# A change to a kernel

A Trainium2 kernel in raw Bass. Each change is traced through the code before it is run; then its result is given, and at the end why.

## The inputs

The reference program's inputs, by name, type and shape:

~~~text
x: float32 [6250, 128]
src: int32 [200000]
dst: int32 [200000]
edge_type_200: int32 [200000]
L0_gnn_emb_rel: float32 [200, 128]
L0_gnn_loop_weight: float32 [128, 128]
L0_gnn_attn_fc_w: float32 [128, 384]
L0_gnn_attn_fc2_w: float32 [1, 128]
L1_gnn_rel_embed: float32 [200, 128]
L1_gnn_W_r1: float32 [128, 128]
L1_gnn_W_sl1: float32 [128, 128]
L1_gnn_W_el1: float32 [128, 128]
L1_gnn_W_r2: float32 [128, 128]
L1_gnn_W_sl2: float32 [128, 128]
L1_gnn_W_el2: float32 [128, 128]
~~~

## The kernel

This version passes the check below. Parts that the changes do not touch are left out, as marked.

~~~python
from contextlib import ExitStack, contextmanager
import concourse.bass as bass
from concourse import mybir
F32 = mybir.dt.float32
BF16 = mybir.dt.bfloat16
I32 = mybir.dt.int32
I16 = mybir.dt.int16
ALU = mybir.AluOpType
ACT = mybir.ActivationFunctionType
AX = mybir.AxisListType.X
P = 128
N, D, R, E = 6250, 128, 200, 200000
R2 = R - P
TN = 125
NT = N // TN
PAIRS = NT // 2
C = 33
HC = C // 2
WIN = C * P
GRAN = 32
EP = 125
EW = E // EP
NS = EW // GRAN
HW = 132
CUTS = ((0, 112), (112, EP))
G = 5
KG = N // G
TG = TN // G
GC = 2
GW = GC * P // GRAN
GB = 128
NGB = -(-KG // GB)
KGP = NGB * GB
HI = NT
CW = G * HI
GROUPS = (4, 4, 4, 4, 3, 3, 3)
JB = max(GROUPS)
BT = len(GROUPS)
GROUP_AT = [sum(GROUPS[:j_]) for j_ in range(BT)]
BCH = JB * GC
HGR = 32
NHG = KGP // HGR
HNODES = HGR * G
XP = 25
NXP = NT // XP
QB = 4
QK = 4
QW = WIN // (QB * QK)
WMG = 3
NWM = C // WMG
ACC_AT = (0, 9, 19, C - 1)
NAC = len(ACC_AT)
BIG = 1e30
SHIFT = 128.0
NBK = 2
RD = 4
HS = HI + 2
HH = HS // 2
RD_WORDS = HH * TN
ND3 = 3 * D
SLOPE = (1.0 / 8.0 + 1.0 / 3.0) / 2.0
EPS = 1e-5
NBMAX = -(-E // WIN)
PADW = -(-(NBMAX * WIN) // P) - E // P + 1
PAD = P * PADW
NODST = 16383.0
GRP = 4
NG = -(-C // GRP)
TGRP = 8
NTG = -(-C // TGRP)
L0_LINKS = 37
GT = 4
NGR = -(-NT // GT)
HOTS = 26
NU = 4
SLEN = 3 * NU
STRETCH, DONE_U = {}, [0] * NGR
# ... lines 78 to 88 left out
STRETCHES = list(STRETCH)
HELD, HELD_AT, HELD_TO = [], {}, {}
for key_ in STRETCHES:
    g_, u_, e_ = STRETCH[key_]
    for i_ in range(-(-(e_ - u_) // NU)):
        HELD_AT[key_ + (i_,)] = len(HELD)
        HELD.append((key_, g_, u_ + i_ * NU, min(u_ + i_ * NU + NU, e_)))
    HELD_TO[key_] = len(HELD)
def tiles_of(g):
    return range(GT * g, min(GT * g + GT, NT))
PIECES, GROUP_TO = [], []
# ... lines 100 to 104 left out
LOWER = len(PIECES)
# ... lines 106 to 109 left out
SEQ = {}
# ... lines 111 to 121 left out
        for b_ in range(NGB):
# ... lines 123 to 131 left out
    def __init__(self, eng, sem, passed):
        self.passed = passed
        self.eng, self.sem, self.base, self.count = eng, sem, 0, 0
    def link(self, ins):
        ins.then_inc(self.sem, 1)
        self.count += 1
        self.eng.wait_ge(self.sem, self.base + self.count)
    def link_alone(self, ins):
        self.link(ins)
        self.eng.nop().then_inc(self.passed, 1)
    @contextmanager
    def turns(self, turn, each, turns):
        outer = self.base + self.count
        self.base, self.count = outer + turn * each, 0
        yield
        assert self.count == each, (self.count, each)
        self.base, self.count = outer + turns * each, 0
def build(nc, x, src, dst, etype, emb_rel, loop_w, fc_w, fc2_w, rel_emb, W_r, W_sl, W_el, out):
    ctx = ExitStack()
    with ctx:
        def sb(name, shape, dt=F32):
            return ctx.enter_context(nc.sbuf_tensor(name, shape, dt))
        def sem(name):
            return ctx.enter_context(nc.semaphore(name))
        def dram(name, shape, dt):
            return nc.dram_tensor(name, shape, dt, kind="Internal").ap()
# ... lines 158 to 166 left out
        AW = 46928
        arena = sb("arena", [P, AW])
        at_ = [0]
        def here(word):
            at_[0] = word
        def carve(shape, dt=F32):
            n = 1
            for d_ in shape[1:]:
                n *= d_
            size = n
            n = n if dt in (F32, I32) else -(-n // 2)
            v_ = arena[:, at_[0]:at_[0] + n]
            at_[0] += n
            assert at_[0] <= AW, at_[0]
            if dt != F32:
                v_ = v_.bitcast(dt)[:, 0:size]
            names = "abcd"[:len(shape) - 1]
            if len(names) > 1:
                v_ = v_.rearrange("p (%s) -> p %s" % (" ".join(names), " ".join(names)), **dict(zip(names[1:], shape[2:])))
            return v_
        hs0 = carve([P, NT, ND3], BF16)
        acc = carve([P, NT, D])
        ROWS_AT = at_[0]
        rows = carve([P, 2, C, HW])
        TOH_AT = at_[0]
        toh = carve([P, C, R], BF16)
        HOTB_AT = at_[0]
# ... lines 194 to 198 left out
        LIST_AT = at_[0]
# ... lines 200 to 203 left out
        AT_AT = at_[0]
        AT = carve([P, HI, TN], BF16)
        OHM_AT = at_[0]
# ... lines 207 to 227 left out
        IDX_AT = 16000 - 2 * KGP
        SRC_AT = at_[0]
        srcl = carve([P, EW], I32)
        REC_AT = at_[0]
        etl = carve([P, EW], I32)
        d16s = carve([P, EW], I16)
        e16s = carve([P, EW], I16)
        assert at_[0] <= 16000
        here(REC_AT)
        recs = carve([P, NS, 2 * GRAN])
        assert at_[0] <= REC_AT + 3200
        here(IDX_AT)
        idx = carve([P, KGP, 2 * GC], BF16)
        here(AT_AT)
        lo = carve([P, EW])
        q_i = lo.bitcast(I32)
        qf = carve([P, EW])
        off = carve([P, EW])
        here(1536)
        recw = carve([P, NGB, GW, 2 * GRAN])
        recc = carve([P, 2, 2, GW * GRAN])
        assert at_[0] <= 8200
        here(LIST_AT)
        xin = carve([P, NT, D])
        assert at_[0] <= AT_AT
        here(HOTB_AT)
        viol = carve([P, EW])
        here(TOH_AT)
        prod = carve([P, XP, D])
# ... lines 257 to 274 left out
        hb = carve([P, 2, GT * TN])
# ... lines 276 to 296 left out
        FS = sb("FS", [P, C])
        LS = sb("LS", [P, C])
# ... lines 299 to 304 left out
        M = sb("M", [P, C])
# ... lines 306 to 309 left out
        XY = sb("XY", [1, 2, P])
# ... lines 311 to 331 left out
        wall = sb("wall", [P, 2, ND3])
# ... lines 333 to 344 left out
        bank01 = [ctx.enter_context(nc.psum_tensor(f"bank{i}", [P, 512], F32)) for i in range(2)]
        pair = [ctx.enter_context(nc.psum_tensor(f"pair{i}", [P, 1024], F32)) for i in range(NBK)]
        bank67 = [ctx.enter_context(nc.psum_tensor(f"bank{i}", [P, 512], F32)) for i in (6, 7)]
        bank = bank01 + [pair[i][:, 512 * j:512 * (j + 1)] for i in range(NBK) for j in range(2)] + bank67
# ... lines 349 to 353 left out
        S = {}
        spare = ("u_done th_ready th_ps cf_ready cf_ps z_ready w_ready wm acc_c fin pb ev oh hotT_ready hot_ready ct_done cte at_stored "
                 "dr_stored ld_dr dr_summed ld_wide self_used self_ps xT xTc relT_ps relT_c relW_ps relW_used deg_ps var recc_ready "
                 "recs_ready st_rec gath0 gath1 ld_w0 ld_w1 ld_xt0 ld_xt1 ld_xt2 x1_ready hT hTc nm h0 h1 r1 res_set hs_ready pd "
                 "sum_read half_done ring0 ring1 ring2 ring3 ring4 h_ready var2 rs2 o_ready").split()
        def s(name):
            if name not in S:
                S[name] = s(spare.pop()) if name.startswith("g_") else sem(name)
            return S[name]
        def seq(*key):
            return SEQ[key]
        def slot(n):
            return bank[2 + 2 * (n % NBK)]
        def half(n):
            return bank[3 + 2 * (n % NBK)]
        def group_of(n, gi):
            return bank[2 + 2 * (n % NBK) + gi // 2][:, gi % 2 * CW:(gi % 2 + 1) * CW]
        def groups_of(n, w):
            two = pair[n % NBK]
            if w == 4:
                return two[:, :].rearrange("p (b f) -> p b f", b=2)[:, :, 0:2 * CW].rearrange("p b (d h) -> p h b d", h=HI)
            return two[:, 0:2 * CW].rearrange("p (d h) -> p h d", h=HI), two[:, 512:512 + CW].rearrange("p (d h) -> p h d", h=HI)
        def per_tile(flat, n):
            return flat.rearrange("p (t d) -> p t d", t=n)
        block = ctx.enter_context(nc.Block())
        def sp_shared(sp):
# ... lines 380 to 390 left out
            for a, b in CUTS:
                sp.dma_start(srcl[a:b], src.rearrange("(p e) -> p e", p=EP)[a:b]).then_inc(s("ld_src"), 16)
            sp.wait_ge(s("cnt_ready"), 1)
            sp.dma_start(starts[0:KGP].rearrange("(h j) -> h j", j=HGR), pf[0:NHG, 0:HGR]).then_inc(s("st_stored"), 16)
# ... lines 395 to 413 left out
        ROWS_STORED = 16 * 2 * NXP
        def sp_fast(sp):
            def load_sources(t, first):
                sp.dma_start(srcw[:, t % 2, :], src[bass.ds(first, WIN)].rearrange("(p c) -> p c", c=C)).then_inc(s("ld_s%d" % (t % 2)), 16)
            def window(t):
                return sp.value_load(plan_i[0:1, t:t + 1], min_val=0, max_val=E - WIN)
            def load_lists(t, first):
                if t >= 2:
                    sp.wait_ge(s("u_done"), t - 1)
                if t >= 2:
                    load_sources(t, first)
                for a, w in ((dst, dstw), (etype, etw)):
                    sp.dma_start(w[:, t % 2, :], a[bass.ds(first, WIN)].rearrange("(p c) -> p c", c=C)).then_inc(s("ld_w%d" % (t % 2)), 16)
                sp.dma_start(xt[0:TN, t % 3, :], x[t * TN:(t + 1) * TN]).then_inc(s("ld_xt%d" % (t % 3)), 16)
            def load_wide(t, first):
                if t >= 1:
                    sp.wait_ge(s("pb"), seq("dr", t - 1, QK - 1) + 1)
                for a, w in ((d16, dB), (e16, eB)):
                    sp.dma_start(w[:], a[bass.ds(first, WIN)].partition_broadcast(P)).then_inc(s("ld_wide"), 16)
            def reshape_terms(t):
                sp.wait_ge(s("ev"), seq("dr", t, QK - 1) + 1)
                for b in range(QB):
                    sp.dma_start(drs[t % 2, :, b * QK * QW:(b + 1) * QK * QW], drow[GRAN * b:GRAN * b + 3].rearrange("p k w -> p (k w)"))\
                        .then_inc(s("dr_stored"), 16)
                sp.wait_ge(s("dr_stored"), 16 * QB * (t + 1))
                if t >= 1:
                    sp.wait_ge(s("dr_summed"), t)
                sp.dma_start(drw[:], drs[t % 2].rearrange("j (p c) -> p j c", c=C)).then_inc(s("ld_dr"), 16)
            def store_counts(t):
                sp.wait_ge(s("ev"), seq("cnt", t, BT - 1) + 1)
                if t + 2 < NT:
                    sp.wait_ge(s("wm"), NWM * (t + 1) + 1)
                sp.dma_start(counts[t][:, 2 * TN:HS * TN], AT[:, :, :].rearrange("p h d -> p (h d)")).then_inc(s("at_stored"), 16)
                sp.wait_ge(s("ev"), seq("turned", t) + 1)
                sp.dma_start(counts[t][:, 0:2 * TN], ctb[:, t % 2, :, :].rearrange("p h d -> p (h d)")).then_inc(s("at_stored"), 16)
            def store_x1(t):
                sp.wait_ge(s("x1_ready"), t + 1)
                sp.dma_start(x1d[t * TN:(t + 1) * TN], yr[0:TN, t % 2, :]).then_inc(s("x1_stored"), 16)
            def load_held(t, k, i):
                if (t, k, i) not in HELD_AT:
                    return
                n = HELD_AT[t, k, i]
                key, g, u0, u1 = HELD[n]
                if n >= 2:
                    sp.wait_ge(s("held_done"), n - 1)
                sp.wait_ge(s("at_stored"), 32 * GT * (g + 1))
                sp.dma_start(held[:, n % 2, 0:GT * (u1 - u0) * TN].rearrange("p (t f) -> p t f", t=GT),
                             counts[GT * g:GT * g + GT, :, u0 * TN:u1 * TN].rearrange("t p f -> p t f")).then_inc(s("held%d" % (n % 2)), 16)
            def load_piece(m):
                k, j, u0, u1 = PIECES[m]
                tiles = tiles_of(j) if k == 0 else range(j, j + 1)
                sp.wait_ge(s("at_stored"), 32 * (tiles[-1] + 1))
                if m >= RD:
                    sp.wait_ge(s("piece_done"), m - RD + 1)
                sp.dma_start(ring[:, m % RD, 0:len(tiles) * (u1 - u0) * TN].rearrange("p (t f) -> p t f", t=len(tiles)),
                             counts[tiles[0]:tiles[-1] + 1, :, u0 * TN:u1 * TN].rearrange("t p f -> p t f"))\
                    .then_inc(s("ring%d" % (m % RD)), 16)
# ... lines 471 to 480 left out
            reshape_terms(0)
            sp.wait_ge(s("recs_ready"), 1)
            for a, b in CUTS:
                sp.dma_start(rec[0:E // GRAN].rearrange("(p j) r -> p j r", p=EP)[a:b], recs[a:b]).then_inc(s("st_rec"), 16)
            for t in range(NT):
                if t + 2 < NT:
                    f2 = window(t + 2)
                    load_lists(t + 2, f2)
                load_held(t, 0, 1)
                if t + 2 < NT:
                    load_wide(t + 2, f2)
                load_held(t, 0, 2)
                if t + 1 < NT:
                    reshape_terms(t + 1)
                else:
                    for m in range(RD):
                        load_piece(m)
                load_held(t, 1, 0)
                load_held(t, 1, 1)
                if t < NT - 1:
                    store_x1(t)
# ... lines 502 to 559 left out
        def act_evac(act, n, o, i):
            act.wait_ge(s("pb"), n + 1)
            act.activation(o, i, ACT.Copy).then_inc(s("ev"), 1)
        def act_fast(act):
            def terms(t):
                if t >= 1:
                    act.wait_ge(s("dr_stored"), 16 * QB * t)
                for k in range(QK):
                    n = seq("dr", t, k)
                    act_evac(act, n, drow[0:99, k, :], slot(n)[0:99, 0:QW])
            def types_in(t):
                n = seq("types", t)
                act_evac(act, n, ctd[0:TN, :], slot(n)[0:TN, 0:R])
            def types(t):
                n = seq("turned", t)
                b_ = slot(n)
                act.wait_ge(s("pb"), n + 1)
                if t >= 2:
                    act.wait_ge(s("at_stored"), 32 * (t - 1))
                    act.wait_ge(s("acc_c"), NAC * (t - 1))
                act.activation(ctb[:, t % 2, 0, :], b_[:, 0:TN], ACT.Copy)
                act.activation(ctb[0:R2, t % 2, 1, :], b_[0:R2, P:P + TN], ACT.Copy).then_inc(s("ev"), 1)
            def batch(t, j):
                if j == 0 and t >= 1:
                    act.wait_ge(s("at_stored"), 32 * t)
                n = seq("cnt", t, j)
                d0, w = GROUP_AT[j] * G, GROUPS[j]
                if w == 4:
                    act_evac(act, n, AT[:, :, d0:d0 + w * G].rearrange("p h (b d) -> p h b d", b=2), groups_of(n, w))
                else:
                    two, one = groups_of(n, w)
                    act.wait_ge(s("pb"), n + 1)
                    act.activation(AT[:, :, d0:d0 + 2 * G], two, ACT.Copy)
                    act.activation(AT[:, :, d0 + 2 * G:d0 + 3 * G], one, ACT.Copy).then_inc(s("ev"), 1)
            def self_in(t):
                act.wait_ge(s("xT"), t + 1)
                act.activation(nT[:, 0, 0:TN], bank[1][:, 0:TN], ACT.Copy).then_inc(s("xTc"), 1)
            def roots(t):
                act.wait_ge(s("var"), t + 1)
                act.activation(nv[0:TN, 1, :], nv[0:TN, 0, :], ACT.Sqrt).then_inc(s("rs1"), 1)
            def node_t(t):
                n = seq("node", t)
                act.wait_ge(s("hT"), t + 1)
                act.activation(nT[:, 1, 0:TN], slot(n)[:, 0:TN], ACT.Copy).then_inc(s("hTc"), 1)
            def node_a(k, t):
                n = k * NT + t
                b_ = half(seq("node", t)) if k == 0 else bank[2 + n % 2]
                act.wait_ge(s("nm"), n + 1)
                if k == 0:
                    act.activation(hs0[0:TN, t, 0:D], b_[0:TN, 2 * D:ND3], ACT.Copy).then_inc(s("h0"), 1)
                else:
                    act.activation(hs1[0:TN, t, 0:D], b_[0:TN, 2 * D:ND3], ACT.Copy, scale=norm[0:TN, t:t + 1]).then_inc(s("h0"), 1)
                if n >= 2:
                    act.wait_ge(s("res_set"), n - 1)
                w = rstd if k == 0 else niso
                act.activation(slt[0:TN, n % 2, :], b_[0:TN, D:2 * D], ACT.Copy, scale=w[0:TN, t:t + 1]).then_inc(s("h0"), 1)
            def node_b(k, t):
                n = k * NT + t
                act.wait_ge(s("r1"), n + 1)
                act.activation(hs[k][0:TN, t, D:2 * D], tmp[0:TN, n % 2, :], ACT.Copy).then_inc(s("h1"), 1)
            def own_turned(t):
                n = seq("node", t)
                act.wait_ge(s("pb"), n + 1)
                act.activation(acc[:, t, 0:TN], slot(n)[:, P:P + TN], ACT.Copy).then_inc(s("ev"), 1)
            def load_x1(t):
                if t >= 3:
                    act.wait_ge(s("x1_used"), t - 2)
                act.dma_start(xt[0:TN, t % 3, :], x1d[t * TN:(t + 1) * TN]).then_inc(s("ld_x1%d" % (t % 3)), 16)
            def store_out(t):
                act.wait_ge(s("o_ready"), t + 1)
                act.dma_start(out[t * TN:(t + 1) * TN], yo[0:TN, t % 4, :]).then_inc(s("out%d" % (t % 4)), 16)
# ... lines 631 to 636 left out
            for t in range(NT):
# ... lines 638 to 645 left out
                for c in range(C):
# ... lines 647 to 651 left out
                    if c % WMG == WMG - 1:
                        r.then_inc(s("wm"), 1)
                if t + 1 < NT:
                    terms(t + 1)
# ... lines 656 to 697 left out
        def pe_shared(pe):
            pe.wait_ge(s("ld_att"), 16 * 5)
            pe.matmul(bank[0][:, 0:ND3], w2[:, 0:1].broadcast_to([P, P]), wfc[:], start=True, stop=True).then_inc(s("vb_ps"), 1)
            pe.matmul(bank[1][:, 0:1], wfc[:, D:2 * D], w2[:, 0:1], start=True, stop=True).then_inc(s("vd_ps"), 1)
            pe.wait_ge(s("hist_ready"), 1)
# ... lines 703 to 710 left out
        def pe_fast(pe):
            pe.wait_ge(s("consts"), 2)
            pe.wait_ge(s("ld_wgt"), 16 * 8)
            def self_in(t):
                pe.wait_ge(s("ld_xt%d" % (t % 3)), 16 * (t // 3 + 1))
                if t >= 1:
                    pe.wait_ge(s("self_used"), t)
                pe.transpose(bank[1][:, 0:TN], xt[0:TN, t % 3, :], ident[0:TN, 0:TN]).then_inc(s("xT"), 1)
            def self_out(t):
                pe.wait_ge(s("xTc"), t + 1)
                pe.matmul(bank[1][0:TN, P:P + D + 1], nT[:, 0, 0:TN], wlp[:, 0:D + 1], start=True, stop=True).then_inc(s("self_ps"), 1)
            def before(n):
                if n >= NBK:
                    pe.wait_ge(s("ev"), n - NBK + 1)
                return slot(n)
            def terms(t):
                pe.wait_ge(s("hotT_ready"), t + 1)
                for k in range(QK):
                    n = seq("dr", t, k)
                    b_ = before(n)
                    for b in range(QB):
                        o = b_[GRAN * b:GRAN * b + 3, 0:QW]
                        cs = slice((b * QK + k) * QW, (b * QK + k + 1) * QW)
                        pe.matmul(o, Zd[0:TN, t % 2, 0:3], hotT[0:TN, cs], start=True, stop=False)
                        pe.matmul(o, Zr[:, 0, 0:3], tohT0[:, cs], start=False, stop=False)
                        r = pe.matmul(o, Zr[0:R2, 1, 0:3], tohT1[0:R2, cs], start=False, stop=True)
                    r.then_inc(s("pb"), 1)
            def types_in(t):
                n = seq("types", t)
                b_ = before(n)
                pe.wait_ge(s("hot_ready"), t + 1)
                for c in range(C):
                    r = pe.matmul(b_[0:TN, 0:R], hotb[:, c, 0:TN], toh[:, c, :], start=(c == 0), stop=(c == C - 1))
                r.then_inc(s("pb"), 1)
            def types(t):
                n = seq("turned", t)
                b_ = before(n)
                pe.wait_ge(s("ev"), seq("types", t) + 1)
                pe.matmul(b_[:, 0:TN], ctd[0:TN, 0:P], identb[0:TN, 0:TN], start=True, stop=True)
                pe.matmul(b_[0:R2, P:P + TN], ctd[0:TN, P:R], identb[0:TN, 0:TN], start=True, stop=True).then_inc(s("pb"), 1)
            def degree(t):
                pe.wait_ge(s("ev"), seq("turned", t) + 1)
                o = sums[0:TN, D + 2:D + 3]
                pe.matmul(o, ctb[:, t % 2, 0, :], onesb[:, 0:1], start=True, stop=False)
                pe.matmul(o, ctb[0:R2, t % 2, 1, :], onesb[0:R2, 0:1], start=False, stop=True)
            def batch(t, j):
                pe.wait_ge(s("oh"), BT * t + j + 1)
                sl = (BT * t + j) % 2
                n = seq("cnt", t, j)
                before(n)
                for gi in range(GROUPS[j]):
                    for c in range(GC):
                        r = pe.matmul(group_of(n, gi), ohl[:, sl, gi * GC + c, :], ohm[:, sl, gi * GC + c, :],
                                      start=(c == 0), stop=(c == GC - 1))
                r.then_inc(s("pb"), 1)
            def unit(o, moving, u, start, stop):
                for j in range(3):
                    js = slice(j * D, (j + 1) * D)
                    if u < 2:
                        n_ = (P, R2)[u]
                        w = relW[0:n_, 0, u, js]
                    else:
                        n_ = TN
                        w = hs0[0:TN, u - 2, js]
                    r = pe.matmul(o, w, moving[0:n_], start=start and j == 0, stop=stop and j == 2)
                return r
            def stretch(t, k, i):
                if (t, k, i) not in HELD_AT:
                    return
                n = HELD_AT[t, k, i]
                key, g, u0, u1 = HELD[n]
                m = STRETCHES.index(key)
                if i == 0 and m >= 1:
                    pe.wait_ge(s("st_read"), m)
                if u1 > 2:
                    pe.wait_ge(s("hs_ready"), u1 - 2)
                pe.wait_ge(s("held%d" % (n % 2)), 16 * (n // 2 + 1))
                part = held[:, n % 2, 0:GT * (u1 - u0) * TN].rearrange("p (t u d) -> p t u d", t=GT, d=TN)
                for u in range(u0, u1):
                    r = unit(per_tile(bank[6][:, 0:GT * TN], GT), part[:, :, u - u0, :], u, u == STRETCH[key][1], u == STRETCH[key][2] - 1)
                r.then_inc(s("held_done"), 1)
            def x1_in(t):
                pe.wait_ge(s("x1_ready"), t + 1)
                b_ = before(seq("node", t))
                pe.transpose(b_[:, 0:TN], yr[0:TN, t % 2, :], ident[0:TN, 0:TN]).then_inc(s("hT"), 1)
            def x1_node(t):
                pe.wait_ge(s("hTc"), t + 1)
                pe.matmul(half(seq("node", t))[0:TN, 0:ND3], nT[:, 1, 0:TN], wall[:, 0, :], start=True, stop=True).then_inc(s("nm"), 1)
            def own_turned(t):
                pe.wait_ge(s("res_set"), t + 1)
                pe.transpose(slot(seq("node", t))[:, P:P + TN], agg2[0:TN, t % 2, :], ident[0:TN, 0:TN]).then_inc(s("pb"), 1)
            pe.transpose(bank[2][:, 0:P], relr[:, 0, :], ident[:])
            pe.transpose(bank[2][:, P:R], relr[0:R2, 1, :], ident[0:R2, 0:R2]).then_inc(s("relT_ps"), 1)
# ... lines 804 to 806 left out
            for k in range(2):
                pe.matmul(bank[4 + k][:, 0:D], relT[:, 0:P], wall[:, k, 2 * D:ND3], start=True, stop=True)
                pe.matmul(bank[4 + k][0:R2, D:2 * D], relT[:, P:R], wall[:, k, 2 * D:ND3], start=True, stop=True).then_inc(s("relW_ps"), 1)
            pe.wait_ge(s("relW_used"), 1)
            terms(0)
            types_in(0)
            types(0)
            for t in range(NT):
# ... lines 815 to 828 left out
                if t >= 1:
                    pe.wait_ge(s("fin"), t)
                pe.wait_ge(s("wm"), NWM * t + 1)
                degree(t)
                for c in range(C):
                    if c % WMG == 0:
                        pe.wait_ge(s("wm"), NWM * t + c // WMG + 1)
                    r = pe.matmul(sums[0:TN, 0:D + 2], hot[:, c % HOTS, :], rows[:, q, c, 0:D + 2], start=(c == 0), stop=(c == C - 1))
                    if c in ACC_AT:
                        r.then_inc(s("acc_c"), 1)
                if t + 1 < NT:
                    terms(t + 1)
                stretch(t, 0, 1)
                stretch(t, 0, 2)
                if t == 0:
                    types_in(1)
                    types(1)
                    for b in range(NGB):
                        n = seq("idx", b)
                        pe.wait_ge(s("recc_ready"), b + 1)
                        b_ = before(n)
                        for m in range(2 * GC):
                            r = pe.transpose(b_[:, m * P:(m + 1) * P], recc[:, b % 2, m // GC, (m % GC) * P:(m % GC + 1) * P], ident[:])
                        r.then_inc(s("pb"), 1)
                    for j in range(BT):
                        batch(0, j)
                else:
                    for j in range(3):
                        batch(t, j)
                    if t + 1 < NT:
                        types_in(t + 1)
                    batch(t, 3)
                    if t + 1 < NT:
                        types(t + 1)
                    stretch(t, 1, 0)
                    for j in range(4, BT):
                        batch(t, j)
                x1_in(t)
                stretch(t, 1, 1)
                x1_node(t)
                stretch(t, 1, 2)
            def node_m(t):
                n = NT + t
                if t % GT == 0:
                    pe.wait_ge(s("h_ready"), t // GT + 1)
                if t >= 2:
                    pe.wait_ge(s("r1"), n - 1)
                    pe.wait_ge(s("h0"), 2 * (n - 1))
                pe.matmul(bank[2 + n % 2][0:TN, 0:ND3], hb[:, t // GT % 2, t % GT * TN:t % GT * TN + TN], wall[:, 1, :], start=True, stop=True)\
                    .then_inc(s("nm"), 1)
            pe.wait_ge(s("self_used"), NT)
            pe.wait_ge(s("st_read"), len(STRETCHES))
            for m in range(LOWER):
                k, g, u0, u1 = PIECES[m]
                w = len(tiles_of(g))
                o = per_tile(bank[(1, 6)[g % 2]][:, 0:w * TN], w)
                if u0 == DONE_U[g] and g >= 2:
                    pe.wait_ge(s("sum_read"), g - 1)
                pe.wait_ge(s("ring%d" % (m % RD)), 16 * (m // RD + 1))
                part = ring[:, m % RD, 0:w * (u1 - u0) * TN].rearrange("p (t u d) -> p t u d", t=w, d=TN)
                for u in range(u0, u1):
                    if u == HS - 1 and g == 0:
                        pe.wait_ge(s("hs_ready"), NT)
                    r = unit(o, part[:, :, u - u0, :], u, u == DONE_U[g], u == HS - 1)
                r.then_inc(s("piece_done"), 1)
                if u1 == HS and g == 0:
                    own_turned(NT - 1)
                if u1 == HS and g >= 1:
                    if g == 1:
                        pe.wait_ge(s("ev"), len(SEQ))
                    for t in tiles_of(g - 1):
                        node_m(t)
            AMID = {6 + 4 * j_: t_ for j_, t_ in enumerate(tiles_of(NGR - 1))}
            for m in range(LOWER, len(PIECES)):
                k, t, u0, u1 = PIECES[m]
                o = bank[4 + t % 2][0:TN, 0:ND3]
                if u0 == 0 and t >= 2:
                    pe.wait_ge(s("sum_read"), NGR + t - 1)
                pe.wait_ge(s("ring%d" % (m % RD)), 16 * (m // RD + 1))
                part = ring[:, m % RD, 0:(u1 - u0) * TN].rearrange("p (u d) -> p u d", d=TN)
                for u in range(u0, u1):
                    if t == 0 and u in AMID:
                        node_m(AMID[u])
                    if t == 0 and u >= 2:
# ... lines 913 to 919 left out
        def dve_shared(v, link):
# ... lines 921 to 963 left out
            v.tensor_tensor(olt[0:EP, :, 0:HGR + 1], t0[:, :, None].broadcast_to([EP, NS, HGR + 1]),
                            thr5[0:EP, None, 0:HGR + 1].broadcast_to([EP, NS, HGR + 1]), ALU.is_lt).then_inc(s("hist_ready"), 1)
            v.tensor_tensor(viol[0:EP, 0:EW - 1], dall[0:EP, 0:EW - 1], dall[0:EP, 1:EW], ALU.is_gt)
            link(v.tensor_tensor(viol[0:EP - 1, EW - 1:EW], dall[0:EP - 1, EW - 1:EW], dnx[0:EP - 1, 0:1], ALU.is_gt))
# ... lines 968 to 974 left out
            def scores(k):
                v.wait_ge(s("ld_x%d" % k), 32)
                if k >= 1:
                    v.wait_ge(s("s_ready"), k)
                ts = slice(k * XP, (k + 1) * XP)
                link(v.tensor_tensor(prod[0:EP], xin[0:EP, ts, :], vb[0:EP, None, 0:D].broadcast_to([EP, XP, D]), ALU.mult))
                v.tensor_reduce(xs[0:EP, ts, D], prod[0:EP], AX, ALU.add).then_inc(s("s_ready"), 1)
# ... lines 982 to 1008 left out
        def dve_fast(v, link):
            def first_scores():
                v.wait_ge(s("gath_x"), 16 * C)
                for c0, c1 in ((0, XP), (XP, C)):
                    w = c1 - c0
                    link(v.tensor_tensor(prod[:, 0:w, :], rows[:, 0, c0:c1, 0:D], vb[:, None, 0:D].broadcast_to([P, w, D]), ALU.mult))
                    link(v.tensor_reduce(rows[:, 0, c0:c1, D], prod[:, 0:w, :], AX, ALU.add))
# ... lines 1016 to 1028 left out
            def split(col, parts, n_):
                link(v.tensor_copy(parts[:, 0:1], col))
                link(v.tensor_tensor(dpart[0:n_, 0:1], col, parts[:, 0:1], ALU.subtract))
                link(v.tensor_copy(parts[:, 1:2], dpart[0:n_, 0:1]))
                return v.tensor_tensor(parts[:, 2:3], dpart[0:n_, 0:1], parts[:, 1:2], ALU.subtract)
# ... lines 1034 to 1037 left out
            def matches(out_, list_, two):
                shape = [P, WIN // 2, 2]
                return v.tensor_tensor(out_.rearrange("p (j t) -> p j t", t=2), list_.rearrange("p (j t) -> p j t", t=2),
                                       two[:, None, :].broadcast_to(shape), ALU.is_equal)
# ... lines 1042 to 1057 left out
            def paired(hot_, col2, n_):
                w = hot_.shape[-1]
                shape = [P, n_, w // 2, 2]
                return v.tensor_tensor(hot_.rearrange("p c (j t) -> p c j t", t=2),
                                       iotap[:, 0:w].rearrange("p (j t) -> p j t", t=2)[:, None, :, :].broadcast_to(shape),
                                       col2[:, :, None, :].broadcast_to(shape), ALU.is_equal)
            def prepare_edges(t):
# ... lines 1065 to 1069 left out
                if t >= 1:
                    v.wait_ge(s("wm"), NWM * t)
                    v.wait_ge(s("acc_c"), NAC * t)
                    v.wait_ge(s("pb"), seq("types", t - 1) + 1)
# ... lines 1074 to 1078 left out
            def terms(t):
                v.wait_ge(s("ld_dr"), 16 * (t + 1))
                link(v.tensor_tensor(dr[:], drw[:, 0, :], drw[:, 1, :], ALU.add))
                v.tensor_tensor(dr[:], dr[:], drw[:, 2, :], ALU.add).then_inc(s("dr_summed"), 1)
            def weights(t):
# ... lines 1084 to 1109 left out
                link(v.scalar_tensor_tensor(M[:], M[:], 0.01, M[:], ALU.mult, ALU.max))
                v.tensor_tensor(z[:, 0:C], le[:], M[:], ALU.subtract).then_inc(s("z_ready"), 1)
            def finalize(t):
                a, yt = sums, yr[0:TN, t % 2, :]
# ... lines 1114 to 1125 left out
            def normalise(t):
                yt = yr[0:TN, t % 2, :]
                v.wait_ge(s("rs1"), t + 1)
                v.reciprocal(norm[0:TN, t:t + 1], nv[0:TN, 1, 1:2])
                v.tensor_tensor(rstd[0:TN, t:t + 1], niso[0:TN, t:t + 1], nv[0:TN, 1, 1:2], ALU.mult)
                link(v.reciprocal(nv[0:TN, 2, 0:1], nv[0:TN, 1, 0:1]))
                v.tensor_tensor(niso[0:TN, t:t + 1], niso[0:TN, t:t + 1], norm[0:TN, t:t + 1], ALU.mult)
                v.tensor_scalar(yt, yt, mv[0:TN, t, 0:1], nv[0:TN, 2, 0:1], ALU.subtract, ALU.mult).then_inc(s("x1_ready"), 1)
            def node_in(k, t):
                n = k * NT + t
                b_ = half(seq("node", t)) if k == 0 else bank[2 + n % 2]
                o = agg2[0:TN, t % 2, :] if k == 0 else acc[0:TN, t, :]
                v.wait_ge(s("nm"), n + 1)
                v.wait_ge(s("h0"), 2 * n + 2)
                if k == 0 and t >= 2:
                    v.wait_ge(s("pb"), seq("node", t - 2) + 1)
                v.scalar_tensor_tensor(o, b_[0:TN, 0:D], iso[0:TN, t:t + 1], slt[0:TN, n % 2, :], ALU.mult, ALU.add)\
                    .then_inc(s("res_set"), 1)
                if n >= 2:
                    v.wait_ge(s("hs_ready"), n - 1)
                r_, hi = b_[0:TN, 2 * D:ND3], hs[k][0:TN, t, 0:D]
                if k == 0:
                    v.tensor_tensor(tmp[0:TN, n % 2, :], r_, hi, ALU.subtract).then_inc(s("r1"), 1)
                else:
                    v.scalar_tensor_tensor(tmp[0:TN, n % 2, :], r_, norm[0:TN, t:t + 1], hi, ALU.mult, ALU.subtract).then_inc(s("r1"), 1)
            def node_out(k, t):
                n = k * NT + t
                v.wait_ge(s("h1"), n + 1)
                v.tensor_tensor(hs[k][0:TN, t, 2 * D:ND3], tmp[0:TN, n % 2, :], hs[k][0:TN, t, D:2 * D], ALU.subtract)\
                    .then_inc(s("hs_ready"), 1)
            def stretch_sum(t, k):
                if (t, k) not in STRETCH:
                    return
                g = STRETCH[t, k][0]
                m = STRETCHES.index((t, k))
                v.wait_ge(s("held_done"), HELD_TO[t, k])
                v.wait_ge(s("ev"), seq("node", GT * g + GT - 1) + 1)
                if m >= 1:
                    v.wait_ge(s("st_read"), m)
                a = acc[:, GT * g:GT * g + GT, 0:TN]
                v.tensor_tensor(a, per_tile(bank[6][:, 0:GT * TN], GT), a, ALU.add).then_inc(s("st_read"), 1)
            def batch(t, j):
                n = BT * t + j
                if j == 0:
                    for kind in range(2):
                        r = v.tensor_copy(idx2[:, t % 2, kind, :].rearrange("p (g c t) -> p g c t", c=GC, t=2),
                                          idx[:, t * TG:(t + 1) * TG, kind * GC:(kind + 1) * GC][:, :, :, None].broadcast_to([P, TG, GC, 2]))
                    link(r)
                if n >= 2:
                    v.wait_ge(s("pb"), seq("cnt", (n - 2) // BT, (n - 2) % BT) + 1)
                c0, n_ = GROUP_AT[j] * GC * 2, GROUPS[j] * GC
                for kind, o in ((0, ohm), (1, ohl)):
                    r = paired(o[:, n % 2, 0:n_, :], idx2[:, t % 2, kind, c0:c0 + n_ * 2].rearrange("p (c t) -> p c t", t=2), n_)
                r.then_inc(s("oh"), 1)
            def records():
                v.wait_ge(s("st_l16"), 64)
                v.wait_ge(s("ld_src"), 32)
                a, b, c, i_ = qf[0:EP], lo[0:EP], off[0:EP], srcl[0:EP]
                link(v.tensor_scalar(a, i_, 1.0 / TN, -0.496, ALU.mult, ALU.add))
                link(v.tensor_copy(q_i[0:EP], a))
                link(v.tensor_copy(a, q_i[0:EP]))
                link(v.scalar_tensor_tensor(b, a, -float(TN), i_, ALU.mult, ALU.add))
                link(v.tensor_scalar(c, b, 0.0, None, ALU.is_lt))
                link(v.tensor_tensor(a, a, c, ALU.subtract))
                link(v.tensor_scalar(c, b, float(TN), None, ALU.is_ge))
                link(v.tensor_tensor(a, a, c, ALU.add))
                v.scalar_tensor_tensor(recs[0:EP, :, GRAN:2 * GRAN], a.rearrange("p (j r) -> p j r", r=GRAN), -float(TN),
                                       i_.rearrange("p (j r) -> p j r", r=GRAN), ALU.mult, ALU.add)
                v.scalar_tensor_tensor(recs[0:EP, :, 0:GRAN], dall[0:EP].rearrange("p (j r) -> p j r", r=GRAN), float(HI),
                                       a.rearrange("p (j r) -> p j r", r=GRAN), ALU.mult, ALU.add).then_inc(s("recs_ready"), 1)
            v.wait_ge(s("st_rows"), ROWS_STORED)
            prepare_wide(0)
            prepare_edges(0)
            records()
            terms(0)
# ... lines 1201 to 1238 left out
            v.wait_ge(s("st_read"), len(STRETCHES))
            def finish(g):
                w = len(tiles_of(g))
                o = hb[:, g % 2, 0:w * TN]
                v.wait_ge(s("piece_done"), GROUP_TO[g])
                v.wait_ge(s("ev"), seq("node", tiles_of(g)[-1]) + 1)
                if g >= 2:
                    v.wait_ge(s("nm"), NT + GT * (g - 1))
                v.tensor_tensor(per_tile(o, w), per_tile(bank[(1, 6)[g % 2]][:, 0:w * TN], w), acc[:, GT * g:GT * g + w, 0:TN], ALU.add)\
                    .then_inc(s("sum_read"), 1)
                v.wait_ge(s("sum_read"), g + 1)
                v.scalar_tensor_tensor(o, o, SLOPE, o, ALU.mult, ALU.max).then_inc(s("h_ready"), 1)
            for g in range(NGR + 1):
                if g < NGR:
                    finish(g)
                if g >= 1:
                    for t in tiles_of(g - 1):
                        node_in(1, t)
                        if t >= 1:
                            node_out(1, t - 1)
            node_out(1, NT - 1)
            def layer_sum(t, o):
                b_, n_ = bank[4 + t % 2], norm[0:TN, t:t + 1]
                v.wait_ge(s("piece_done"), LOWER + 2 * t + 2)
                link(v.scalar_tensor_tensor(o, b_[0:TN, 0:D], n_, acc[0:TN, t, :], ALU.mult, ALU.add))
                link(v.scalar_tensor_tensor(o, b_[0:TN, D:2 * D], n_, o, ALU.mult, ALU.add))
                v.scalar_tensor_tensor(o, b_[0:TN, 2 * D:ND3], n_, o, ALU.mult, ALU.add).then_inc(s("sum_read"), 1)
                v.wait_ge(s("sum_read"), NGR + t + 1)
            def normalised(t):
                yt = yo[0:TN, t % 4, :]
                v.wait_ge(s("rs2"), t + 1)
                link(v.reciprocal(rstd[0:TN, t:t + 1], rstd[0:TN, t:t + 1]))
                v.tensor_scalar(yt, yt, mv[0:TN, t, 0:1], rstd[0:TN, t:t + 1], ALU.subtract, ALU.mult).then_inc(s("o_ready"), 1)
            for t in range(NT):
                o, yt = h1r[0:TN, t % 4, :], yo[0:TN, t % 4, :]
# ... lines 1274 to 1321 left out
        def g_tile(t_, i):
            return t_[:, bass.ds(i, 1), :].rearrange("p a f -> p (a f)")
# ... lines 1324 to 1340 left out
            def lists(b, *pairs):
                for a, w in pairs:
                    sp.dma_start(w[:, 0, :], a[bass.ds(b * WIN, WIN)].rearrange("(p c) -> p c", c=C)).then_inc(s("g_win"), 16)
# ... lines 1344 to 1377 left out
            def nodes(k):
                with act.Fori(0, NT) as i:
                    act.wait_ge(s("g_tp%d" % k), i + 1)
                    act.activation(nT[:, 0, :], bank[0][:, 0:P], ACT.Copy).then_inc(s("g_xt%d" % k), 1)
# ... lines 1382 to 1415 left out
        def pe_general(pe):
# ... lines 1417 to 1425 left out
            def nodes(k, rhs, width):
                with pe.Fori(0, NT) as i:
                    pe.wait_ge(s("g_sg%d" % k), i + 1)
                    pe.transpose(bank[0][:, 0:P], slt[:, 0, :], ident[:]).then_inc(s("g_tp%d" % k), 1)
                    pe.wait_ge(s("g_xt%d" % k), i + 1)
                    pe.matmul(bank[1][:, 0:width], nT[:, 0, :], rhs, start=True, stop=True).then_inc(s("g_mp%d" % k), 1)
# ... lines 1432 to 1481 left out
            for k in (1, 2):
# ... lines 1483 to 1490 left out
                with pe.Fori(0, NT) as i:
# ... lines 1492 to 1495 left out
                    pe.sem_clear(s("g_fs"))
                    pe.matmul(bank[6][0:TN, 0:D], g_sT[:, 0:TN], wall[:, k - 1, 2 * D:ND3], start=True, stop=True).then_inc(s("g_fo"), 1)
        def dve_general(v):
            gc = [0]
            def link(ins):
                ins.then_inc(s("g_seq"), 1)
                gc[0] += 1
                v.wait_ge(s("g_seq"), gc[0])
            def turn_over(*names):
                for n_ in names:
                    v.sem_clear(s("g_" + n_))
                v.sem_clear(s("g_seq"))
                gc[0] = 0
# ... lines 1509 to 1586 left out
            with v.Fori(0, NBMAX) as b:
# ... lines 1588 to 1598 left out
                link(v.tensor_tensor(u[:], g_rows[:, :, D], g_rv[:], ALU.add))
                v.tensor_scalar(g_up[:, 0:C], u[:], low, 1.0, ALU.subtract, ALU.add).then_inc(s("g_up"), 1)
                v.wait_ge(s("g_upT_ps"), 1)
                link(v.tensor_copy(g_upT[0:C, :], bank[2][0:C, 256:256 + P]))
# ... lines 1603 to 1620 left out
                    def max_of(o, top):
                        link(v.scalar_tensor_tensor(t0, top, low1, bt, ALU.add, ALU.add))
                        link(v.scalar_tensor_tensor(o, t0, 0.01, t0, ALU.mult, ALU.max))
# ... lines 1624 to 1663 left out
            def layer_norm(k):
                v.wait_ge(s("rs"), 2 if k == 0 else 3)
                if k == 0:
                    v.reciprocal(norm[0:TN], norm[0:TN])
                link(v.reciprocal(rstd[0:TN], rstd[0:TN]))
                turn_over()
                with v.Fori(0, NT) as i:
                    one = bass.ds(i, 1)
                    a = g_acc[0:TN, one, 0:D].rearrange("p a f -> p (a f)")
                    v.tensor_scalar(a, a, mv[0:TN, one, 0:1].rearrange("p a f -> p (a f)"), rstd[0:TN, one],
                                    ALU.subtract, ALU.mult).then_inc(s("g_ns1") if k == 0 else s("g_fin"), 1)
            layer_norm(0)
            v.wait_ge(s("g_ns1"), NT)
# ... lines 1677 to 1738 left out
        def _(sp):
            sp_shared(sp)
            sp.wait_ge(s("ok_ready"), 1)
            ok = sp.value_load(ok_i[0:1, 0:1], min_val=0, max_val=1)
            with sp.If(ok):
                sp_fast(sp)
            with sp.Else():
                sp.wait_ge(s("gath_x"), 16 * C)
                sp_general(sp)
        @block.gpsimd
        def _(pool):
            pool_shared(pool)
            pool.wait_ge(s("ok_ready"), 1)
            ok = pool.value_load(ok_i[0:1, 0:1], min_val=0, max_val=1)
            with pool.If(ok):
                pool_fast(pool)
            with pool.Else():
                pool.wait_ge(s("gath_x"), 16 * C)
                pool_general(pool)
        @block.scalar
        def _(act):
            act_shared(act)
            act.wait_ge(s("ok_ready"), 1)
            ok = act.value_load(ok_i[0:1, 0:1], min_val=0, max_val=1)
            with act.If(ok):
                act_fast(act)
            with act.Else():
                act.wait_ge(s("gath_x"), 16 * C)
                act_general(act)
        @block.tensor
        def _(pe):
            pe_shared(pe)
            pe.wait_ge(s("ok_ready"), 1)
            ok = pe.value_load(ok_i[0:1, 0:1], min_val=0, max_val=1)
            with pe.If(ok):
                pe_fast(pe)
            with pe.Else():
                pe.wait_ge(s("gath_x"), 16 * C)
                pe_general(pe)
        @block.vector
        def _(v):
            ch = Chain(v, s("dve_seq"), s("dve_passed"))
            dve_shared(v, ch.link)
            v.wait_ge(s("ok_ready"), 1)
            ok = v.value_load(ok_i[0:1, 0:1], min_val=0, max_val=1)
            with v.If(ok):
                dve_fast(v, ch.link)
            with v.Else():
                v.wait_ge(s("gath_x"), 16 * C)
                dve_general(v)
_INS = ['x', 'src', 'dst', 'edge_type_200', 'L0_gnn_emb_rel', 'L0_gnn_loop_weight', 'L0_gnn_attn_fc_w', 'L0_gnn_attn_fc2_w',
        'L1_gnn_rel_embed', 'L1_gnn_W_r1', 'L1_gnn_W_sl1', 'L1_gnn_W_el1', 'L1_gnn_W_r2', 'L1_gnn_W_sl2', 'L1_gnn_W_el2']
def kernel(**inputs):
# ... lines 1792 to 1797 left out
    for name in _INS:
        v = _np.ascontiguousarray(inputs[name])
        arrays[f"in_{name}_dram"] = v
        a[name] = nc.dram_tensor(f"in_{name}_dram", v.shape, _mybir.dt.from_np(v.dtype), kind="ExternalInput").ap()
    out = nc.dram_tensor("out_0_dram", (N, D), F32, kind="ExternalOutput").ap()
# ... lines 1803 to 1809 left out
~~~

## The check

Each version is built for the chip and then run in the instruction-level simulator with its race detector on. The run must end, and the outputs must be finite and agree with the reference within bounds. A version can fail by a data race, a semaphore race, a deadlock, NaN or inf, wrong values, a read of memory that it has not written, or a refusal by the build. The simulator fills memory that was never written with NaN and refuses most reads of bytes that still belong to an earlier tile.

## Change 1, to the kernel above

~~~diff
--- before.py
+++ after.py
@@ -52,6 +52,7 @@
 NAC = len(ACC_AT)
 BIG = 1e30
 SHIFT = 128.0
+TO_WHOLE = 12582912.0
 NBK = 2
 RD = 4
 HS = HI + 2
@@ -239,10 +240,7 @@
         here(IDX_AT)
         idx = carve([P, KGP, 2 * GC], BF16)
         here(AT_AT)
-        lo = carve([P, EW])
-        q_i = lo.bitcast(I32)
         qf = carve([P, EW])
-        off = carve([P, EW])
         here(1536)
         recw = carve([P, NGB, GW, 2 * GRAN])
         recc = carve([P, 2, 2, GW * GRAN])
@@ -364,6 +362,8 @@
             return SEQ[key]
         def slot(n):
             return bank[2 + 2 * (n % NBK)]
+        def node_bank(t):
+            return bank[(2, 3, 0)[t % 3]]
         def half(n):
             return bank[3 + 2 * (n % NBK)]
         def group_of(n, gi):
@@ -441,8 +441,6 @@
                 sp.dma_start(drw[:], drs[t % 2].rearrange("j (p c) -> p j c", c=C)).then_inc(s("ld_dr"), 16)
             def store_counts(t):
                 sp.wait_ge(s("ev"), seq("cnt", t, BT - 1) + 1)
-                if t + 2 < NT:
-                    sp.wait_ge(s("wm"), NWM * (t + 1) + 1)
                 sp.dma_start(counts[t][:, 2 * TN:HS * TN], AT[:, :, :].rearrange("p h d -> p (h d)")).then_inc(s("at_stored"), 16)
                 sp.wait_ge(s("ev"), seq("turned", t) + 1)
                 sp.dma_start(counts[t][:, 0:2 * TN], ctb[:, t % 2, :, :].rearrange("p h d -> p (h d)")).then_inc(s("at_stored"), 16)
@@ -487,9 +485,9 @@
                     f2 = window(t + 2)
                     load_lists(t + 2, f2)
                 load_held(t, 0, 1)
+                load_held(t, 0, 2)
                 if t + 2 < NT:
                     load_wide(t + 2, f2)
-                load_held(t, 0, 2)
                 if t + 1 < NT:
                     reshape_terms(t + 1)
                 else:
@@ -603,7 +601,7 @@
                 act.activation(nT[:, 1, 0:TN], slot(n)[:, 0:TN], ACT.Copy).then_inc(s("hTc"), 1)
             def node_a(k, t):
                 n = k * NT + t
-                b_ = half(seq("node", t)) if k == 0 else bank[2 + n % 2]
+                b_ = half(seq("node", t)) if k == 0 else node_bank(t)
                 act.wait_ge(s("nm"), n + 1)
                 if k == 0:
                     act.activation(hs0[0:TN, t, 0:D], b_[0:TN, 2 * D:ND3], ACT.Copy).then_inc(s("h0"), 1)
@@ -839,7 +837,6 @@
                 if t + 1 < NT:
                     terms(t + 1)
                 stretch(t, 0, 1)
-                stretch(t, 0, 2)
                 if t == 0:
                     types_in(1)
                     types(1)
@@ -853,7 +850,9 @@
                     for j in range(BT):
                         batch(0, j)
                 else:
-                    for j in range(3):
+                    batch(t, 0)
+                    stretch(t, 0, 2)
+                    for j in range(1, 3):
                         batch(t, j)
                     if t + 1 < NT:
                         types_in(t + 1)
@@ -871,13 +870,14 @@
                 n = NT + t
                 if t % GT == 0:
                     pe.wait_ge(s("h_ready"), t // GT + 1)
-                if t >= 2:
-                    pe.wait_ge(s("r1"), n - 1)
-                    pe.wait_ge(s("h0"), 2 * (n - 1))
-                pe.matmul(bank[2 + n % 2][0:TN, 0:ND3], hb[:, t // GT % 2, t % GT * TN:t % GT * TN + TN], wall[:, 1, :], start=True, stop=True)\
+                if t >= 3:
+                    pe.wait_ge(s("r1"), n - 2)
+                    pe.wait_ge(s("h0"), 2 * (n - 2))
+                pe.matmul(node_bank(t)[0:TN, 0:ND3], hb[:, t // GT % 2, t % GT * TN:t % GT * TN + TN], wall[:, 1, :], start=True, stop=True)\
                     .then_inc(s("nm"), 1)
             pe.wait_ge(s("self_used"), NT)
             pe.wait_ge(s("st_read"), len(STRETCHES))
+            owed = []
             for m in range(LOWER):
                 k, g, u0, u1 = PIECES[m]
                 w = len(tiles_of(g))
@@ -890,14 +890,16 @@
                     if u == HS - 1 and g == 0:
                         pe.wait_ge(s("hs_ready"), NT)
                     r = unit(o, part[:, :, u - u0, :], u, u == DONE_U[g], u == HS - 1)
+                    if u >= DONE_U[g] + 2 and owed and u < u1 - 1:
+                        node_m(owed.pop(0))
                 r.then_inc(s("piece_done"), 1)
-                if u1 == HS and g == 0:
-                    own_turned(NT - 1)
-                if u1 == HS and g >= 1:
-                    if g == 1:
+                if u1 == HS:
+                    if g == 0:
+                        own_turned(NT - 1)
                         pe.wait_ge(s("ev"), len(SEQ))
-                    for t in tiles_of(g - 1):
+                    for t in owed:
                         node_m(t)
+                    owed = list(tiles_of(g))
             AMID = {6 + 4 * j_: t_ for j_, t_ in enumerate(tiles_of(NGR - 1))}
             for m in range(LOWER, len(PIECES)):
                 k, t, u0, u1 = PIECES[m]
@@ -1133,7 +1135,7 @@
                 v.tensor_scalar(yt, yt, mv[0:TN, t, 0:1], nv[0:TN, 2, 0:1], ALU.subtract, ALU.mult).then_inc(s("x1_ready"), 1)
             def node_in(k, t):
                 n = k * NT + t
-                b_ = half(seq("node", t)) if k == 0 else bank[2 + n % 2]
+                b_ = half(seq("node", t)) if k == 0 else node_bank(t)
                 o = agg2[0:TN, t % 2, :] if k == 0 else acc[0:TN, t, :]
                 v.wait_ge(s("nm"), n + 1)
                 v.wait_ge(s("h0"), 2 * n + 2)
@@ -1180,15 +1182,9 @@
             def records():
                 v.wait_ge(s("st_l16"), 64)
                 v.wait_ge(s("ld_src"), 32)
-                a, b, c, i_ = qf[0:EP], lo[0:EP], off[0:EP], srcl[0:EP]
+                a, i_ = qf[0:EP], srcl[0:EP]
                 link(v.tensor_scalar(a, i_, 1.0 / TN, -0.496, ALU.mult, ALU.add))
-                link(v.tensor_copy(q_i[0:EP], a))
-                link(v.tensor_copy(a, q_i[0:EP]))
-                link(v.scalar_tensor_tensor(b, a, -float(TN), i_, ALU.mult, ALU.add))
-                link(v.tensor_scalar(c, b, 0.0, None, ALU.is_lt))
-                link(v.tensor_tensor(a, a, c, ALU.subtract))
-                link(v.tensor_scalar(c, b, float(TN), None, ALU.is_ge))
-                link(v.tensor_tensor(a, a, c, ALU.add))
+                link(v.tensor_scalar(a, a, TO_WHOLE, TO_WHOLE, ALU.add, ALU.subtract))
                 v.scalar_tensor_tensor(recs[0:EP, :, GRAN:2 * GRAN], a.rearrange("p (j r) -> p j r", r=GRAN), -float(TN),
                                        i_.rearrange("p (j r) -> p j r", r=GRAN), ALU.mult, ALU.add)
                 v.scalar_tensor_tensor(recs[0:EP, :, 0:GRAN], dall[0:EP].rearrange("p (j r) -> p j r", r=GRAN), float(HI),
@@ -1249,13 +1245,13 @@
                 v.wait_ge(s("sum_read"), g + 1)
                 v.scalar_tensor_tensor(o, o, SLOPE, o, ALU.mult, ALU.max).then_inc(s("h_ready"), 1)
             for g in range(NGR + 1):
-                if g < NGR:
-                    finish(g)
                 if g >= 1:
                     for t in tiles_of(g - 1):
                         node_in(1, t)
                         if t >= 1:
                             node_out(1, t - 1)
+                if g < NGR:
+                    finish(g)
             node_out(1, NT - 1)
             def layer_sum(t, o):
                 b_, n_ = bank[4 + t % 2], norm[0:TN, t:t + 1]
~~~

### Trace

1. Hunks in order.
   - `TO_WHOLE` is a new constant.
   - `lo`, `q_i` and `off` leave the arena, and `qf` moves to `AT_AT`.
   - `node_bank(t)` gives banks 2, 3, 0 in rotation.
   - `store_counts` loses a wait on `wm`.
   - SP issues `load_held(t,0,2)` before `load_wide(t+2)`.
   - ACT `node_a(1,t)`, PE `node_m` and DVE `node_in(1,t)` use `node_bank`.
   - PE `stretch(t,0,2)` moves behind `batch(t,0)`.
   - `node_m` waits on a distance of three tiles, not two.
   - `owed` spreads `node_m` into the next group's pieces, and the wait `ev >= len(SEQ)` moves to g=0.
   - `records` rounds with one instruction.
   - DVE runs `node_in` of group g-1 before `finish(g)`.

2. Rounding: does it give floor(i/125)? Take i = 125q + r with r in 0..124.
   - The first instruction gives q + r/125 - 0.496, between q-0.496 and q+0.496.
   - q is at most 49, so fp32 error is a few 1e-6, against a margin of 0.004.
   - 12582912 is 1.5·2^23, where fp32 spacing is 1. Adding it rounds to q + 12582912 and subtracting it leaves q exactly. For r=0, q=0, 12582911.504 goes to 12582912, then 0.
   - The Trainium skill states that VectorE computes in fp32 through chained fp32 ALU stages, so the sum is rounded between the two operations.
   - The removed corrections therefore have nothing left to correct.

3. Order inside `records`: each of the two writes of `a` passes through `link`, so it has landed before the next read. The two `recs` writes read `a` with `i_` and `a` with `dall`, all written before. `Chain.link` counts for itself. The records call stands outside any printed `turns` block, so six fewer links upset no printed constant.

4. Memory: `qf` is 1600 words at `AT_AT`. The old three arrays took 4800 words from the same start, so the new footprint lies inside the old one. `AT` is 50·125/2 = 3125 words and is first written by ACT `batch(0,0)`, after `pb` from PE, which waits for `oh` from DVE `batch`. `records` stands before the DVE tile loop's start, so that order holds. Whether a hidden line still names `lo` or `off` is not shown.

5. Does the removed `wm` wait leave `at_stored` ambiguous? Two stores per tile add 16 each.
   - `store_counts(t)` still waits for `ev` of `cnt(t, BT-1)`.
   - ACT `batch(t,0)` comes before that and waits `at_stored >= 32*t`. Hence the stores of tiles 0..t-1 have landed before tile t's are issued. For t=1 that is 32, for t=25 it is 800.
   - Only one pair is in flight, so every wait at a multiple of 32 has one meaning.
   - `AT` is protected from the next tile by the same wait in `batch(t+1,0)`, and `ctb` by `at_stored >= 32*(t-1)` in `types`. The `wm` wait carried no data.

6. SP order: could `load_held(t,0,2)` block `load_wide(t+2)` in a cycle? It waits `held_done >= n-1`, that is entry n-2, which is (t,0,0), and `at_stored` for a whole group. (t,0,0) is earlier PE work than `stretch(t,0,1)`. Wide lists of tile t+2 serve a later tile, so nothing earlier depends on them. `reshape_terms(t+1)` follows on SP, and PE `terms(t+1)` needs `hotT_ready`, from lists already loaded.

7. PE order: `stretch(t,0,2)` now needs `batch(t,0)`, hence `oh >= 7t+1`.
   - Bank 6 is not touched by `batch`, whose banks are 2 to 5, so the open sum there survives.
   - At t=0 no entry can exist, since a group needs four stored tiles.
   - A cycle would arise if DVE ran `stretch_sum(t,0)` ahead of `batch(t,0)`. The DVE tile loop is left out, so this is not decided here.
   - `stretch(t,1,0)` still comes later and waits `st_read`. `load_held(t,1,1)` can wait for the moved unit, and `batch(t,0)` needs only `ev` from two slots earlier, not that tile's stores.

8. `node_bank` reuse. For t=3 (n=53), bank 2 was last used by t=0 (n=50).
   - The wait is `r1 >= 51` and `h0 >= 102`, exactly tile 0's `r1` and its two ACT reads.
   - For t=25, n=75: `r1 >= 73` is tile 22, same bank 0+... 25%3=1 and 22%3=1, both bank 3. For t=49: tile 46, bank 3.
   - Between ACT and DVE on one bank, `node_in` waits `h0 >= 2n+2`. No PSUM collision follows.

9. First uses, t=0,1,2 without a wait. Is anything else still in banks 2, 3 and 0?
   - Banks 2 and 3: `ev >= len(SEQ)` is now passed at the end of g=0, before any `node_m`, and covers the ACT evacuations, `own_turned(49)` included. DVE reads of `half` are covered by `hs_ready >= NT` at g=0, u=HS-1.
   - Bank 0: its layer-one map (`sums` probably) is in left-out lines. All of that tile-49 work feeds `x1_ready`, then `hs_ready` 50, so it is over as well.
   - The group pieces use banks 1 and 6, the last pieces banks 4 and 5.

10. Can the moved `ev` wait hang? It needs ACT `own_turned(49)`, whose `pb` PE has just posted and whose `res_set` 50 exists. The old order demanded it before `node_m(0)`, so ACT must already do it before `node_a(1,0)`. It closes.

11. Interleaving by hand.
    - g=0: `owed` is empty, then tiles 0..3.
    - g=1: `node_m(0)` waits `h_ready >= 1`, from `finish(0)`, which needs only g=0 pieces. The rest of `owed` is flushed by the end of g=1. DVE does `node_in` 0..3, then `finish(1)`.
    - g=2: start waits `sum_read >= 1`; `node_m(4)` waits `h_ready >= 2` from `finish(1)`, whose pieces are issued. g=3 waits `sum_read >= 2`, also `finish(1)`.
    - `node_out(1,3)` comes after `node_in(1,4)`, which needs `hs_ready >= 53`, i.e. `node_out(1,2)`, already run.
    - g=12: tiles 44..47 are flushed and 48, 49 remain, issued by `AMID` at u=6 and u=10. DVE ran `finish(12)` first, giving `h_ready` 13. No cycle.
    - `hb[g%2]`: `finish(g)` waits `nm >= 50+4(g-1)`, so group g-2 has been read.

12. `acc`: `finish(g)` reads group g and `node_in` of g-1 writes other tiles; its own tiles are written only afterwards, behind `sum_read >= g+1`. `slt` and `tmp` keep two slots with `res_set >= n-1` and `hs_ready >= n-1`, untouched by the third bank. `hs1` may now be written during g=1 rather than after it; its address is not printed, but later pieces read the same live buffers in either version.

13. Weighing: no printed line yields a fault. The riskiest new access is `node_m(2)` writing bank 0, closed by `hs_ready >= NT` and `ev >= len(SEQ)` ahead of it. The remaining doubt is the hidden DVE place of `stretch_sum(t,0)` against `batch(t,0)`, a possible deadlock. The forecast is that the version should pass.

Verdict before the run: it passes the check (chance of passing: 79 in 100).

### Result

The version passed the check. It also gave the right result on a Trainium2 chip.

## Why change 1 passed

A near version deadlocked:

~~~text
DeadlockException: Deadlock detected!
simulate(): machine quiescent with 17 timeline(s) still parked — deadlock:
  core 0 I-12655: parked on SemWait { wait: SyncWait { sync_type: semaphore, id: 156, ant_name: Some("r1"), wait_mode: sem_ge_imm, wait_value: Some(59), wait_reg: None }, receive_overhead_ns: 8 }
  core 0 I-2330: parked on SemWait { wait: SyncWait { sync_type: semaphore, id: 144, ant_name: Some("piece_done"), wait_mode: sem_ge_imm, wait_value: Some(5), wait_reg: None }, receive_overhead_ns: 0 }
[cut]
~~~

From that version to this one:

~~~diff
--- before.py
+++ after.py
@@ -1246,6 +1246,4 @@
                 v.scalar_tensor_tensor(o, o, SLOPE, o, ALU.mult, ALU.max).then_inc(s("h_ready"), 1)
             for g in range(NGR + 1):
-                if g < NGR:
-                    finish(g)
                 if g >= 1:
                     for t in tiles_of(g - 1):
@@ -1253,4 +1251,6 @@
                         if t >= 1:
                             node_out(1, t - 1)
+                if g < NGR:
+                    finish(g)
             node_out(1, NT - 1)
             def layer_sum(t, o):
~~~

The riskiest place is the new interleaving. PE now issues `node_m(owed.pop(0))` between units of the next group's pieces, so `piece_done` for that group can depend on DVE's progress with the previous one. `node_m` needs `r1` from three tiles earlier.

The line that keeps this right is DVE's order: `node_in(1, t)` for `tiles_of(g - 1)`, and only then `finish(g)`. The rule comes from the code and the message: an in-order DVE must not wait for a group's pieces before doing the work that PE needs to complete them.

The near version put `finish(g)` first. Its wait `r1` at 59 fits `pe.wait_ge(s("r1"), n - 2)` with n = 61, tile 11, issued inside group 3's pieces. It needs `r1` from tile 8. Tiles 8, 9 and 10 need only 56, 57 and 58, which tiles 5 to 7 supply. Tile 10 had passed its wait for 58, so DVE had run `node_in(1, 7)`; after `node_out(1, 6)`, next in its order is `finish(3)`, which waits for group 3's `piece_done`. The printed `piece_done` wait at 5 may be that one or SP's in `load_piece(8)`, where `m - RD + 1` is also 5; the message names no engine and `GROUP_TO` is not printed. `node_in(1, 8)` stood behind `finish(3)`, so neither PE nor DVE moved.

In the passing order, `node_m(8)` lets `node_in(1, 8)` run and raise `r1` to 59. PE then completes group 3, and DVE reaches `finish(3)`. Starting group 4 needs `sum_read` at 3, from `finish(2)`, already run.

The trace in hindsight. The forecast was right. Step 11 decided it: it placed `node_in` of the previous group before `finish(g)` and found no cycle, but did not test the `r1` wait of a group's fourth tile inside the next group's pieces, which is where the near version stopped. Step 13 put the greatest risk at `node_m(2)` and bank 0 instead.



The pass settles, for the simulated run, the doubt of step 7 about `stretch_sum(t,0)` and `batch(t,0)`, and that of step 4 about hidden uses of `lo` or `off`. Step 7 rested on the left-out DVE tile loop, step 9 on a guess that bank 0 holds `sums`, and step 12 on the unprinted address of `hs1`. The chip run also gave the right result.

To carry over. When matmuls of one group are interleaved into the next group's pieces, check each semaphore they wait on against the in-order consumer: the work that raises it must stand before that consumer's wait for those same pieces to finish.
